# A change to a kernel

A Trainium2 kernel in raw Bass. Each change is traced through the code before it is run; then its result is given, and at the end why.

## The inputs

From the reference program:

~~~python
kernel_name = 'mk_metaformer_d2_conv_nchw1024_r4_f7f9a3'
~~~

The reference program's inputs, by name, type and shape:

~~~text
x: float32 [32, 256, 14, 14]
L0_conv_c1_centroids: float32 [64, 16, 4]
L0_conv_c1_lut: float32 [64, 16, 64]
L0_conv_c1_invt: float32 []
L0_conv_c2_centroids: float32 [64, 16, 9]
L0_conv_c2_lut: float32 [64, 16, 64]
L0_conv_c2_invt: float32 []
L0_conv_c3_centroids: float32 [16, 16, 4]
L0_conv_c3_lut: float32 [16, 16, 256]
L0_conv_c3_invt: float32 []
L0_conv_bn1_g: float32 [64]
L0_conv_bn1_b: float32 [64]
L0_conv_bn2_g: float32 [64]
L0_conv_bn2_b: float32 [64]
L0_conv_bn3_g: float32 [256]
L0_conv_bn3_b: float32 [256]
L0_ffn_router_w: float32 [32, 256]
L0_ffn_expert_weights: float32 [32, 256, 256]
L1_conv_W1: float32 [8, 16, 256]
L1_conv_b1: float32 [8, 16]
L1_conv_W2: float32 [8, 256, 16]
L1_conv_b2: float32 [8, 256]
L1_conv_Wg: float32 [8, 256]
L1_conv_bg: float32 [8]
L1_ffn_Wm: float32 [256, 256]
L1_ffn_bm: float32 [256]
L1_ffn_expert_emb: float32 [32, 16]
L1_ffn_W1: float32 [16, 32, 128]
L1_ffn_b1: float32 [16, 128]
L1_ffn_W2: float32 [16, 128, 32]
L1_ffn_b2: float32 [16, 32]
L1_ffn_Wo: float32 [256, 256]
L1_ffn_bo: float32 [256]
~~~

## The kernel

This version passes the check below. Parts that the changes do not touch are left out, as marked.

~~~python
from contextlib import ExitStack
import concourse.bass as bass
from concourse import mybir
F32 = mybir.dt.float32
F32R = mybir.dt.float32r
U32 = mybir.dt.uint32
ALU = mybir.AluOpType
ACT = mybir.ActivationFunctionType
AX = mybir.AxisListType
B, C, HH = 32, 256, 14
HW = HH * HH
IMGS = 2
CH = IMGS * HW
T = B // IMGS
SUB = 98
NSUB = CH // SUB
# ... lines 17 to 21 left out
NH, NE, HD, HID = 8, 16, 32, 128
NEG = -3.0e38
EPS_LN_C, EPS_LN_T = 1e-6, 1e-5
def wait(eng, sem, value):
    if not (isinstance(value, int) and value <= 0):
        eng.wait_ge(sem, value)
def staged(eng, front, back, count=T, slots=1, late=None):
# ... lines 29 to 46 left out
def build(nc, x, c1T, c2T, c3T, invts, lut1, lut2, lut3, bn1, bn2, bn3, routerT, w_moe,
          se_w1T, se_b1, se_w2T, se_b2, se_wgT, se_bg, wm, bm, emb, w1, b1, w2, b2, wo, bo, out):
    with ExitStack() as ctx:
        def sb(name, shape, dt=F32):
            return ctx.enter_context(nc.sbuf_tensor(name, shape, dt))
        def sem(name):
            return nc.alloc_semaphore(name=name)
# ... lines 54 to 122 left out
        s_zero, s_zf = sem("s_zero"), sem("s_zf")
# ... lines 124 to 126 left out
        s_const = sem("s_const")
        s_go = sem("s_go")
# ... lines 129 to 141 left out
        s_set = sem("s_set")
        s_iota = sem("s_iota")
        s_inv, s_cen = sem("s_inv"), [sem(f"s_cen{i}") for i in range(3)]
        s_lut = [sem(f"s_lut{i}") for i in range(3)]
# ... lines 146 to 245 left out
        class Centroids:
            def __init__(self, sb2, name, which, KP, blocks, per, groups, mask, bank):
# ... lines 248 to 258 left out
                self.small, self.w, self.cs, self.hi, self.ind = (sem(f"{name}_{x}") for x in ("small", "w", "cs", "hi", "ind"))
# ... lines 260 to 284 left out
            def indices(self, eng):
                ps = self.ps.rearrange("p (g c) -> p g c", g=self.groups)
                eng.wait_ge(self.cs, 1)
                eng.tensor_copy(self.c_hi, ps).then_inc(self.hi, 1)
                eng.wait_ge(self.hi, 1)
                eng.tensor_tensor(self.c_lo, ps, self.c_hi.bitcast(F32), ALU.subtract).then_inc(self.hi, 1)
                eng.scalar_tensor_tensor(out=self.c_tm, in0=self.c_hi.bitcast(F32), scalar=row16[:, 0:1],
                                         in1=b_sel[:, 0:self.groups], op0=ALU.mult, op1=ALU.add).then_inc(self.hi, 1)
                eng.wait_ge(self.hi, 3)
                eng.scalar_tensor_tensor(out=self.ind_w[:], in0=self.c_lo, scalar=row17[:, 0:1],
                                         in1=self.c_tm, op0=ALU.mult, op1=ALU.add).then_inc(self.ind, 1)
        class Norm:
            def __init__(self, name, eps, bank=None):
                self.eps = eps
                self.bank = psM[:] if bank is None else bank
                self.mean, self.dev, self.sqr, self.var, self.log, self.rstd, self.done = (
                    sem(f"{name}_{x}") for x in ("mean", "dev", "sqr", "var", "log", "rstd", "done"))
# ... lines 302 to 326 left out
        def bn_coefs(name, halves, P, gb):
            s = sem(f"{name}_bn")
# ... lines 329 to 353 left out
        def amm8(name, first, KP, which, lut_s, blocks, mask, Y, SR):
            per = 64 // blocks
            with phase() as c2:
# ... lines 357 to 378 left out
                S = {x: sem(f"{name}_{x}") for x in (
                    "wr", "one", "full", "frow", "xsum", "mean", "dev", "sqr", "sqs", "var", "ln", "rstd", "nrm", "vr", "nsc", "max",
                    "tr", "nmt", "sc", "exp", "z", "lz", "rec", "bc", "mul", "look", "lut", "out", "st")}
                ld = [sem(f"{name}_ld{u}") for u in range(3)]
# ... lines 383 to 691 left out
        def bn_pairs(name, gb):
            s = sem(f"{name}_bn")
# ... lines 694 to 724 left out
        s_pad0, s_pad, s_padst = sem("s_pad0"), sem("s_pad"), [sem(f"s_padst{q}") for q in range(PQ)]
# ... lines 726 to 748 left out
        with phase() as c2:
# ... lines 750 to 762 left out
            S = {x: sem(f"c_{x}") for x in (
# ... lines 764 to 837 left out
                                mm = eng.matmul(ps4[:, i, 0:HALF], b_sel[p:p + 32, 0], rzb[p:p + 32], start=True, stop=True)
                            mm.then_inc(S["bc"], 1)
                        if live(f):
                            wait(eng, S["max"], (f + 1) * NSUB)
                            for sub in range(NSUB):
                                mm = eng.transpose(psN[:, 0, sub * SUB:(sub + 1) * SUB], nm[:, sub], ident[0:SUB, 0:SUB])
                            mm.then_inc(S["tr"], 1)
                        if live(m):
                            wait(eng, S["exp"], m + 1)
                            wait(eng, S["max"], min(m + 2, T) * NSUB)
                            for i in range(4):
                                p = 32 * (2 * (i % 2) + i // 2)
                                mm = eng.matmul(psN[p:p + 32, 1, 0:HALF], z_sel[:, 2], exs[:, m % 2, i], start=True, stop=True,
                                                tile_position=(0, p))
                            mm.then_inc(S["z"], 1)
                @block.vector
                def _(eng):
                    def negmax(f, b):
                        wait(eng, S["nsc"], f * 2 + b + 1)
                        if b == 0:
                            wait(eng, S["tr"], f)
                        for h in range(2):
                            eng.tensor_reduce(nm[:, 2 * b + h, 64 * b:64 * b + 64].rearrange("p (j x) -> p j x", j=2)[:, :, 0:8],
                                              psN[0:SUB, b, h * 256:(h + 1) * 256].rearrange("p (j c k) -> p j c k", j=2, k=KC), AX.X,
                                              ALU.max, negate=True).then_inc(S["max"], 1)
                    def statistics(t):
                        wait(eng, S["out"], t + 1)
                        for o in range(2):
                            eng.bn_stats(stats[:, o, t], OUT[:, o, t])
                    K.scale(eng)
                    K.spread(eng)
                    eng.wait_ge(K.w, 2)
                    eng.tensor_copy(wb_r[:], wb.rearrange("p a k -> p (a k)")).then_inc(S["wr"], 1)
                    eng.tensor_copy(cb_r[:], cb.rearrange("p a k -> p (a k)")).then_inc(S["wr"], 1)
                    eng.wait_ge(S["one"], 2)
                    for s in range(T + 5):
                        f, l = s - 1, s - 3
                        if live(f):
                            negmax(f, 0)
                            negmax(f, 1)
                        if f == 0:
                            K.indices(eng)
                        if live(l):
                            wait(eng, S["bc"], l + 1)
                            wait(eng, S["lut"], l)
                            eng.tensor_tensor(at4[:], exs[:, l % 2], ps4[:, :, 0:HALF], ALU.mult).then_inc(S["mul"], 1)
                        if live(l - 2):
                            statistics(l - 2)
                @block.scalar
                def _(eng):
                    for s in range(T + 4):
                        n, f, m, l = s, s - 1, s - 2, s - 3
                        if live(m):
                            wait(eng, S["sc"], m + 1)
                            wait(eng, S["mul"], m - 1)
                            eng.activation(exs[:, m % 2], ps4[:, :, 0:HALF], ACT.Exp).then_inc(S["exp"], 1)
                        if live(n):
                            wait(eng, S["sc"], n - 2)
                            wait(eng, S["yr"], n - 2)
                            eng.activation(y[:, n % 3], YB[:, n], ACT.Relu, bias=bnb[:, 0:1], scale=bns[:, 0:1]).then_inc(S["y"], 1)
                        if live(l - 1):
                            wait(eng, S["lut"], l)
                            eng.activation(OUT[:, :, l - 1], psMO[:, :, 0:CH], ACT.Copy).then_inc(S["out"], 1)
                        if live(f):
                            wait(eng, S["tr"], f + 1)
                            eng.activation(nmT[:], psN[:, 0, 0:CH], ACT.Copy).then_inc(S["nmt"], 1)
                        if live(m):
                            wait(eng, S["z"], m + 1)
                            eng.activation(rzb[:], psN[:, 1, 0:HALF], ACT.Ln).then_inc(S["lz"], 1)
                            wait(eng, S["lz"], m + 1)
                            eng.activation(rzb[:], rzb[:], ACT.Exp, scale=-1.0).then_inc(S["rec"], 1)
# ... lines 909 to 915 stand in the diff
        q_wb = [sem(f"q_wb{a}") for a in range(3)]
        q_st = [sem(f"q_st{a}") for a in range(2)]
        w1_r = sb("w1_r", [128, NE, HID], F32R)
        b1_s = sb("b1_s", [HID, NE])
        b2_s = sb("b2_s", [128, 4])
        bo_s = sb("bo_s", [128, 2])
        foldm = sb("fold", [128, HD])
        rs16 = sb("rs16", [SUB, 6, NSUB * NH])
        rev16 = sb("rev16", [SUB, NE])
        rev_i = sb("rev_i", [SUB, NE], U32)
        wts = sb("wts", [128, CH])
        d_ctx = phase()
        def sbd(name, shape, dt=F32):
            return d_ctx.enter_context(nc.sbuf_tensor(name, shape, dt))
        w_moe_s = BIG
        SLOT = sbd("SLOT", [SUB, NT, 2], U32)
        P12 = sbd("P12", [SUB, NT, 2])
        EID = sbd("EID", [1, TILES], U32)
        GC = 2
        NGR = T // GC
        GS = GC * NSUB
        XB = 5
        r_ctx = ExitStack()
        def sbr(name, shape, dt=F32):
            return r_ctx.enter_context(nc.sbuf_tensor(name, shape, dt))
        router_s = sbr("router_s", [128, 2, E0])
        before = sbr("before", [SUB, SUB])
        before_r = sbr("before_r", [SUB, SUB], F32R)
        iota_i = sbr("iota_i", [SUB, E0 + TILES + 1], U32)
        rev = sbr("rev", [SUB, E0])
        tiles_f = sbr("tiles_f", [E0, TILES])
        expert_f = sbr("expert_f", [E0, 1])
        xnb = sbr("xnb", [SUB, XB, NSUB, C])
        dl = sbr("dl", [SUB, GS, E0])
        exa = sbr("exa", [SUB, GS, E0])
        am = sbr("am", [SUB, GS, E0])
        sc2 = sbr("sc2", [SUB, GS, E0])
        MK = sbr("MK", [SUB, 2, GS, E0])
        MS = sbr("MS", [SUB, GS, E0], F32R)
        MM = sbr("MM", [SUB, 2, GS, E0])
        mx = sbr("mx", [SUB, 6, GS])
        sl = sbr("sl", [SUB, 2, GS])
        rows_s = sbr("rows_s", [SUB, 2, E0])
        st = sbr("st", [E0, 2, 3])
        col = sbr("col", [E0, 8])
        vec = sbr("vec", [E0, 3])
        rhs_n = sbr("rhs_n", [E0, E0])
        rhs_v = sbr("rhs_v", [E0, 3, E0])
        owned = sbr("owned", [E0, TILES])
        pre = [at[:], rz[:]]
        psL, psP = psN[:, 0], psN[:, 1]
        tot_ps, nb_ps, rows_ps = psP[0:E0, 480:481], psP[0:E0, 481:482], psP[0:SUB, 288:288 + 2 * E0]
        D = {k: sem(f"d_{k}") for k in ("w", "set", "const", "pre", "relu", "x1", "mean", "dev", "sqr", "var", "log", "rstd", "nrm",
                                        "tr", "lgd", "ev", "dl", "exp", "top", "e2", "mask", "tot", "rank", "rhsn", "nb", "rhsv", "rows",
                                        "rowv", "slot", "own", "eid", "chain", "wm")}
        d_ld = [sem(f"d_ld{u}") for u in range(2)]
        d_sc = [sem(f"d_sc{b}") for b in range(XB)]
        def freed_by(e):
            last = 0
            for h in range(2):
                lo, hi = max(512 * e, T * CH * h), min(512 * e + 512, T * CH * (h + 1))
                if lo < hi:
                    last = max(last, (hi - 1 - T * CH * h) // CH + 1)
            return last
        def of_chunk(t):
            return V[:, :, t]
        with nc.Block() as block:
            @block.sync
            def _(eng):
                eng.dma_start(router_s[:], routerT.rearrange("(h p) e -> p h e", p=128)).then_inc(D["w"], 16)
                todo = sorted(range(E0), key=lambda e: (freed_by(e), e))
                def weights(chunks):
                    while todo and freed_by(todo[0]) <= chunks:
# ... lines 989 to 1000 left out
            def _(eng):
                eng.memset(before[:], 1.0).then_inc(D["set"], 1)
# ... lines 1003 to 1006 left out
                eng.memset(owned[:], 0.0).then_inc(D["set"], 1)
                eng.wait_ge(D["set"], 2)
                eng.affine_select(out=before[:], in_=before[:], compare_op=ALU.is_ge, fill=0.0, base=-1,
                                  pattern=[[1, SUB]], channel_multiplier=-1).then_inc(D["set"], 1)
# ... lines 1011 to 1013 left out
                eng.wait_ge(D["set"], 3)
# ... lines 1015 to 1272 left out
        X = {k: sem(f"x_{k}") for k in ("tr", "ev", "mm", "y")}
        x_ld = [sem(f"x_ld{u}") for u in range(2)]
        x_st = [sem(f"x_st{u}") for u in range(2)]
# ... lines 1276 to 1329 left out
        RT2 = 16
        EARLY = 2
# ... lines 1332 to 1338 left out
        def route_tile(r, i):
            if r < EARLY:
                return early_tile(2 + r % 2) if i == EXP else early[i]
            return rt[:, i + r % 2 if i == EXP else i]
        GATE_STORES = []
        for r in range(T):
            cuts = [r * CH] + [c for c in range(0, NTOK, UT) if r * CH < c < (r + 1) * CH] + [(r + 1) * CH]
            GATE_STORES.append([(a // UT, a % UT, a - r * CH, b - a) for a, b in zip(cuts, cuts[1:])])
        def stored_gates(r):
            return 16 * sum(len(s) for s in GATE_STORES[:r])
        def gates_ps(use):
            return ps4[:, 3, 64:64 + CH] if use < EARLY else psY[use % 2]
        def route(eng, r, steps):
# ... lines 1352 to 1355 left out
            for i in steps:
                if i == 0:
                    wait(eng, q_ex[r % 2], (r // 2 + 1) * 16)
                wait(eng, Q["rt"], r * RT2 + i)
# ... lines 1360 to 1366 left out
                    m = eng.tensor_tensor(L(EQ), L(EQ), revb, ALU.mult)
                if i in (4, 11):
                    m = eng.tensor_reduce(S_(2 if i == 4 else 3), L(EQ), AX.X, ALU.max)
                if i in (5, 12):
                    m = eng.tensor_tensor(L(M1 if i == 5 else M2), L(EQ), many(2 if i == 5 else 3), ALU.is_equal)
                if i == 6:
                    m = eng.reciprocal(S_(5), S_(4))
                if i == 7:
                    m = eng.scalar_tensor_tensor(out=L(L2), in0=L(M1), scalar=NEG, in1=L(EXP), op0=ALU.mult, op1=ALU.add)
                if i == 8:
                    m = eng.tensor_reduce(S_(1), L(L2), AX.X, ALU.max)
                if i == 13:
                    m = eng.tensor_tensor(L(M2), L(M1), L(M2), ALU.add)
                if i == 14:
                    m = eng.tensor_tensor(L(M2), L(EXP), L(M2), ALU.mult)
                if i == 15:
                    m = eng.tensor_tensor(L(M1), L(M2), many(5), ALU.mult)
                m.then_inc(Q["rt"], 1)
        def route_load(eng, r):
            wait(eng, Q["rt"], (r - 1) * RT2)
            eng.dma_start(route_tile(r, EXP).rearrange("p s e -> p (s e)"), ex_d.ap()[r]).then_inc(q_ex[r % 2], 16)
        def route_pe(eng, r, use):
            wait(eng, Q["rt"], (r + 1) * RT2)
            wait(eng, Q["got"], use if r < EARLY else use - 1)
            for s in range(NSUB):
                m = eng.transpose(gates_ps(use)[:, s * SUB:(s + 1) * SUB],
                                  route_tile(r, M1)[:, s * NH:(s + 1) * NH].rearrange("p h e -> p (h e)"), ident[0:SUB, 0:SUB])
            m.then_inc(Q["put"], 1)
        def route_copy(eng, r, use):
            wait(eng, Q["put"], use + 1)
            wait(eng, q_wst, stored_gates(r))
            eng.tensor_copy(wts[:], gates_ps(use)[:, 0:CH]).then_inc(Q["got"], 1)
        def route_store(eng, r, use):
            wait(eng, Q["got"], use + 1)
            for c, at_, off, n in GATE_STORES[r]:
                eng.dma_start(wt_d.ap()[c].rearrange("h e n -> (h e) n")[:, at_:at_ + n], wts[:, off:off + n]).then_inc(q_wst, 16)
        H = {k: sem(f"h_{k}") for k in ("w", "set", "scl", "w0", "y", "tr", "x2", "mean1", "dev1", "sq1", "var1", "log1", "rstd1", "n1",
                                        "ys", "gate", "max", "gexp", "hid", "div", "gtr", "gt", "bc", "mul", "w2", "sgx", "sig", "x3",
                                        "mean2", "dev2", "sq2", "var2", "log2", "rstd2", "n2", "lin", "hs", "hi", "lo", "lgd", "mx", "dl", "exp")}
        GB = 3
        h_g = [sem(f"h_g{b}") for b in range(GB)]
        f_hst = sem("f_hst")
        f_wst = [sem(f"f_wst{u}") for u in range(2)]
        hs_d = nc.dram_tensor("hs_d", [2, C, T * CH], F32)
        wt_d = nc.dram_tensor("wt_d", [-(-(T * CH) // 256), NH, NE, 256], F32)
        ex_d = nc.dram_tensor("ex_d", [T, SUB, NSUB * NH * NE], F32)
        HE = NH * NE
        SE_E = 8
        SC = sbd("SC", [128, T, 2, IMGS])
        gath = sbd("gath", [SUB, GB, NSUB * 2, C])
        yn = sbd("yn", [SUB, 2, NSUB, C])
        w1t = sbd("w1t", [128, 2, 128])
        wgt = sbd("wgt", [128, 2, SE_E])
        w2t = sbd("w2t", [128, C])
        b1t = sbd("b1t", [128, 1])
        b2t = sbd("b2t", [SE_E, C])
        bgt = sbd("bgt", [1, SE_E])
        gate = sbd("gate", [IMGS, 2, SE_E])
        gs = sbd("gs", [IMGS, 3])
        gT = sbd("gT", [SE_E, IMGS])
        hid = sbd("hid", [128, IMGS])
        sg = sbd("sg", [128, 2, IMGS])
        wm_s = sbd("wm_s", [128, 2, C])
        bm_s = sbd("bm_s", [128, 2])
        embd = sbd("embd", [128, 4, NE])
        dlf = sbd("dlf", [SUB, NSUB * NH, NE])
        exf = sbd("exf", [SUB, 2, NSUB * NH, NE])
        mxf = sbd("mxf", [SUB, NSUB * NH])
        hs = BIG[:, 2 * T * CH:2 * T * CH + 4 * CH].rearrange("p (u h c) -> p u h c", u=2, h=2)
        hs_r = xs.bitcast(F32R)
        sq2, rs2 = ex, at[:, 0]
# ... lines 1438 to 1445 stand in the diff
            return row.unsqueeze(1).to_broadcast([128, 2, CH])
        with nc.Block() as block:
            @block.sync
            def _(eng):
                for dst, src in ((w1t[:], se_w1T.rearrange("(h p) e -> p h e", p=128)), (wgt[:], se_wgT.rearrange("(h p) e -> p h e", p=128)),
                                 (w2t[:], se_w2T), (b1t[:], se_b1), (b2t[:], se_b2), (bgt[:], se_bg),
                                 (wm_s[:], wm.rearrange("(h p) e -> p h e", p=128)), (bm_s[:], bm)):
                    eng.dma_start(dst, src).then_inc(H["w"], 16)
                eng.wait_ge(H["set"], 1)
                for q in range(4):
                    eng.dma_start(embd[32 * q:32 * q + 32, q], emb).then_inc(H["w"], 16)
                for q in range(4):
                    eng.dma_start(w1_s[32 * q:32 * q + 32], w1).then_inc(Q["w"], 16)
                eng.dma_start(b1_s[:], b1).then_inc(Q["w"], 16)
                eng.dma_start(b2_s[:], b2).then_inc(Q["w"], 16)
                eng.dma_start(bo_s[:], bo).then_inc(Q["w"], 16)
                for c in range(T):
                    wait(eng, H["lo"], c + 1)
                    for i in range(2):
                        eng.dma_start(hs_d.ap()[i].rearrange("(h p) (t c) -> t p h c", h=2, t=T)[c], hs_r[:, i].bitcast(F32)).then_inc(f_hst, 16)
                    wait(eng, H["exp"], c + 1)
                    eng.dma_start(ex_d.ap()[c], exf[:, c % 2].rearrange("p s e -> p (s e)")).then_inc(f_wst[c % 2], 16)
                    if 2 <= c < 2 + EARLY:
# ... lines 1469 to 1481 stand in the diff
                eng.iota(rev_i[:], pattern=[[-1, NE]], base=NE, channel_multiplier=0).then_inc(Q["set"], 1)
                eng.wait_ge(Q["set"], 1)
                eng.tensor_copy(rev16[:], rev_i[:]).then_inc(Q["set"], 1)
                eng.memset(foldm[:], 0.0).then_inc(Q["set"], 1)
                for r in range(4):
                    eng.wait_ge(Q["set"], r + 3)
                    eng.affine_select(out=foldm[:], in_=foldm[:], compare_op=ALU.not_equal, fill=1.0,
                                      base=-32 * r, pattern=[[-1, HD]], channel_multiplier=1).then_inc(Q["set"], 1)
                def gather(c):
                    wait(eng, H["w0"], c - GB + 1)
                    wait(eng, H["y"], 2 * (c - GB + 1))
                    for s in range(NSUB):
                        for j in range(2):
                            eng.indirect_dma_start(gath[:, c % GB, 2 * s + j], None, yg_d.ap(),
                                                   bass.IndirectOffsetOnAxis(ap=SLOT[:, c * NSUB + s, j:j + 1], axis=0)).then_inc(h_g[c % GB], 16)
                def split(c):
                    wait(eng, H["hs"], c + 1)
                    wait(eng, f_hst, c * 32)
                    eng.tensor_copy(hs_r[:, 0], hs[:, c % 2]).then_inc(H["hi"], 1)
                    wait(eng, H["hi"], c + 1)
                    eng.tensor_tensor(hs_r[:, 1], hs[:, c % 2], hs_r[:, 0].bitcast(F32), ALU.subtract).then_inc(H["lo"], 1)
                LEAD = 8
                for c in range(T + LEAD):
                    if live(c):
                        gather(c)
                    if live(c - LEAD):
                        split(c - LEAD)
            @block.vector
            def _(eng):
                def weigh_second(c):
                    wait(eng, h_g[c % GB], (c // GB + 1) * 16 * NSUB * 2)
                    wait(eng, H["w0"], c + 1)
                    for s in range(NSUB):
                        m = eng.scalar_tensor_tensor(out=yn[:, c % 2, s], in0=gath[:, c % GB, 2 * s + 1],
                                                     scalar=P12[:, c * NSUB + s, 1:2], in1=yn[:, c % 2, s],
                                                     op0=ALU.mult, op1=ALU.add)
                        if s % 2 == 1:
                            m.then_inc(H["y"], 1)
                def add_experts(c):
                    wait(eng, H["tr"], c + 1)
                    eng.tensor_tensor(V[:, :, c], V[:, :, c], psN[:, :, 0:CH], ALU.add).then_inc(H["x2"], 1)
                def deviation_1(c):
                    wait(eng, H["mean1"], c + 1)
                    eng.tensor_tensor(OUT[:, :, c], V[:, :, c], both(psM[:, 0:CH]), ALU.subtract).then_inc(H["dev1"], 1)
                def normalise_1(c):
                    wait(eng, H["rstd1"], c + 1)
                    eng.tensor_tensor(OUT[:, :, c], OUT[:, :, c], both(rs[:]), ALU.mult).then_inc(H["n1"], 1)
                    wait(eng, H["n1"], c + 1)
                    eng.tensor_reduce(YS[:, c], OUT[:, :, c].rearrange("p h (b w) -> p h b w", b=IMGS), AX.X, ALU.add).then_inc(H["ys"], 1)
                def gate_max(c):
                    wait(eng, H["gate"], c + 1)
                    eng.tensor_reduce(gs[:, 0:1], gate_ps, AX.X, ALU.max, negate=True).then_inc(H["max"], 1)
                def gate_share(c):
                    wait(eng, H["gexp"], c + 1)
                    eng.reciprocal(gs[:, 2:3], gs[:, 1:2]).then_inc(H["div"], 1)
                    wait(eng, H["div"], 2 * c + 1)
                    eng.tensor_scalar(gate[:, 1], gate[:, 0], gs[:, 2:3], None, ALU.mult).then_inc(H["div"], 1)
                def gate_hidden(c):
                    wait(eng, H["bc"], c + 1)
                    wait(eng, H["hid"], c + 1)
                    eng.tensor_tensor(hid[:], hid[:], bc_ps, ALU.mult).then_inc(H["mul"], 1)
                def excite(c):
                    wait(eng, H["sgx"], c + 1)
                    eng.tensor_scalar(sg[:], sg[:], 1.0, None, ALU.add).then_inc(H["sig"], 1)
                    wait(eng, H["sig"], 2 * c + 1)
                    eng.reciprocal(SC[:, c], sg[:]).then_inc(H["sig"], 1)
                    wait(eng, H["sig"], 2 * c + 2)
                    for h in range(2):
                        for b in range(IMGS):
                            w_ = slice(b * HW, (b + 1) * HW)
                            m = eng.scalar_tensor_tensor(out=V[:, h, c, w_], in0=OUT[:, h, c, w_], scalar=SC[:, c, h, b:b + 1],
# ... lines 1553 to 1572 left out
                for s in range(1, T + 7):
# ... lines 1574 to 1595 left out
                    if s == 3:
                        eng.wait_ge(Q["w"], 7 * 16)
                        eng.tensor_copy(w1_r[:], w1_s[:]).then_inc(Q["hi"], 1)
                    if s in (4, 5):
                        eng.wait_ge(Q["hi"], 1)
                        rows = slice(32 if s == 4 else 96, 64 if s == 4 else 128)
                        eng.tensor_tensor(w1_r[rows], w1_s[rows], w1_r[rows].bitcast(F32), ALU.subtract).then_inc(Q["hi"], 1)
                        eng.wait_ge(Q["set"], 2)
                    if s in EARLY_STEPS:
                        r, steps = EARLY_STEPS[s]
                        route(eng, r, steps)
                        if steps[-1] == RT2 - 1:
                            route_copy(eng, r, r)
            @block.scalar
            def _(eng):
# ... lines 1611 to 1650 left out
                def sigmoid_exp(c):
                    wait(eng, H["w2"], c + 1)
# ... lines 1653 to 1681 left out
            def _(eng):
# ... lines 1683 to 1729 left out
                def gate_out(c):
# ... lines 1731 to 1735 left out
                    m.then_inc(H["w2"], 1)
                def linear(c):
                    wait(eng, H["n2"], c + 1)
                    wait(eng, H["hs"], c)
                    for m_ in range(2):
                        for h in range(2):
                            m = eng.matmul(ps4[:, m_, 0:CH], wm_s[:, h, m_ * 128:(m_ + 1) * 128], vv[:, c % 2, h],
                                           start=(h == 0), stop=(h == 1))
                    m.then_inc(H["lin"], 1)
                def logits(c):
                    wait(eng, H["hs"], c + 1)
                    wait(eng, H["dl"], c)
                    for s in range(NSUB):
                        for m_ in range(2):
                            dst = psL[:, s * HE + m_ * 64:s * HE + m_ * 64 + 64]
                            m = eng.matmul(dst, hs[:, c % 2, m_, s * SUB:(s + 1) * SUB],
                                           embd[:].rearrange("p a e -> p (a e)"), start=True, stop=True)
                    m.then_inc(H["lgd"], 1)
                eng.wait_ge(H["w"], 16 * 12)
                eng.wait_ge(H["scl"], 1)
                for s in range(1, T + 7):
                    if live(s - 2):
                        mean_1(s - 2)
                    if live(s - 6):
                        linear(s - 6)
                    if live(s - 2):
                        wait(eng, H["dev1"], s - 1)
                    if live(s - 4):
                        gate_out(s - 4)
                    if live(s - 2):
                        variance_1(s - 2)
                    if live(s - 3):
                        gate_in(s - 3)
                    if live(s - 1):
                        turn(s - 1)
                    if live(s - 5):
                        variance_2(s - 5)
                    if live(s - 3):
                        gate_turn(s - 3)
                    if live(s - 6):
                        logits(s - 6)
                    if live(s - 3):
                        gate_spread(s - 3)
                    if live(s - 4):
                        mean_2(s - 4)
                    if s in EARLY_STEPS:
                        r, steps = EARLY_STEPS[s]
                        if steps[-1] == RT2 - 1:
                            route_pe(eng, r, r)
        d_ctx.close()
        BLK = 512
        UNITS = [(UT * (w // 2), UT, 4 * (w % 2), 4) for w in range(2 * (NTOK // UT))]
        UNITS.append((NTOK // UT * UT, NTOK % UT, 0, NH))
        NU = len(UNITS)
        NG = 4 * NU
        NB = 2
        PARTS = [(c * UT, min(UT, NTOK - c * UT)) for c in range(-(-NTOK // UT))]
        hid = BIG[:, 0:16 * BLK].rearrange("p (m c) -> p m c", m=8)
        gacc = BIG[:, 16 * BLK:20 * BLK].rearrange("p (a c) -> p a c", a=2)
        gsum = BIG[:, 20 * BLK:24 * BLK].rearrange("p (a c) -> p a c", a=2)
        wb = BIG[:, 24 * BLK:30 * BLK].rearrange("p (a c) -> p a c", a=3)
        fin = BIG[:, 30 * BLK:30 * BLK + 2 * UT].rearrange("p (a c) -> p a c", a=2)
        comb = ex[:].rearrange("p h c -> p (h c)")[:, 0:2 * UT].rearrange("p (a c) -> p a c", a=2)
        w2_s = sb("w2_s", [HID, NE, HD])
        wo_s = sb("wo_s", [128, 2, C])
        x_r = sb("x_r", [128, 2, NB * BLK], F32R)
        ps_ctx.close()
        psA = [ctx.enter_context(nc.psum_tensor(f"psA{a}", [128, NB * BLK], F32)) for a in range(3)]
        psY = [ctx.enter_context(nc.psum_tensor(f"psY{a}", [128, BLK], F32)) for a in range(2)]
        rt = sb("rt", [SUB, 6, NSUB * NH, NE])
        FOLD = {4 * w + 6: w for w in range(NU)}
        LAST = {8 * c + 11 + m_: (c, m_) for c in range(len(PARTS) - 1) for m_ in range(2)}
# ... lines 1808 to 1817 stand in the diff
            for i in range(RT2):
                STEPS.setdefault(over + i * PACE // RT2, []).append((r, i))
        SLOTS = 4 * NU + 5
        EXTRAS, EXTRA_USE, BLOCK_USE, uses = {}, {}, {}, EARLY
        for k in range(SLOTS):
            EXTRAS[k] = [kind for kind, table in (("last", LAST), ("route", ROUTE), ("fold", FOLD)) if k in table]
            for kind in EXTRAS[k]:
                EXTRA_USE[kind, k] = uses
                uses += 1
# ... lines 1827 to 1832 stand in the diff
        for tok, n in PARTS:
            cuts = [tok] + [c for c in range(0, NTOK, HW) if tok < c < tok + n] + [tok + n]
            STORES.append([(a // HW, a % HW, a - tok, b - a) for a, b in zip(cuts, cuts[1:])])
        def stored(c):
            return 16 * sum(len(s) for s in STORES[:c])
        def tokens(c):
            tok, n = PARTS[c]
            return V[:].rearrange("p h t c -> p h (t c)")[:, :, tok:tok + n]
        def heads_load(eng, w):
            wait(eng, Q["mm1"], 16 * (w - 1))
            tok, n, head, heads = UNITS[w]
            for r in range(4):
                eng.dma_start(x_r[32 * r:32 * r + 32, w % 2, 0:heads * n].bitcast(F32).rearrange("p (q c) -> p q c", q=heads),
                              hs_d.ap()[r // 2, 32 * head:32 * (head + heads), tok:tok + n].rearrange(
                                  "(q p) c -> p q c", q=heads)).then_inc(q_stk[w % 2], 16)
        def gates_load(eng, g):
            wait(eng, Q["got"], done_group(g - 3))
            tok, n, head, heads = UNITS[g // 4]
            for e in range(4):
                src = wt_d.ap()[tok // UT, head:head + heads, g % 4 * 4 + e, 0:n]
                eng.dma_start(wb[32 * e:32 * e + 32, g % 3].rearrange("p (q c) -> p q c", q=heads),
                              src.partition_broadcast(32)).then_inc(q_wb[g % 3], 16)
        with nc.Block() as block:
# ... lines 1856 to 1862 stand in the diff
                for k in range(SLOTS):
                    if k % 4 == 0 and k // 4 + 1 < NU:
                        heads_load(eng, k // 4 + 1)
                    for r in LOADS.get(k, ()):
                        route_load(eng, r)
                    if k in ROUTE:
                        route_store(eng, ROUTE[k], EXTRA_USE["route", k])
                    if k + 2 < NG:
                        wait(eng, q_wst, stored_gates(sum(need <= k + 2 for need in NEEDED)))
                        gates_load(eng, k + 2)
                    if k in LAST:
                        c, m_ = LAST[k]
                        wait(eng, Q["got"], EXTRA_USE["last", k] + 1)
                        for image, at_, off, n in STORES[c]:
                            eng.dma_start(out[image, m_ * 128:(m_ + 1) * 128, at_:at_ + n],
                                          fin[:, m_, off:off + n]).then_inc(q_st[m_], 16)
                for m_ in range(2):
                    eng.wait_ge(q_st[m_], stored(len(PARTS)))
            @block.gpsimd
            def _(eng):
                for w in range(NU):
                    for g in range(1, 4):
                        a = 3 * w + g - 1
                        wait(eng, Q["got"], done_group(4 * w + g))
                        wait(eng, Q["acc"], a)
                        eng.tensor_tensor(gacc[:, w % 2], gacc[:, w % 2], gsum[:, a % 2], ALU.add).then_inc(Q["acc"], 1)
            @block.tensor
            def _(eng):
                def first(m):
                    w = m // 16
                    if m % 16 == 0:
                        wait(eng, q_stk[w % 2], (w // 2 + 1) * 64)
                    wait(eng, Q["gel"], m - 2)
                    for b in range(NB):
                        mm = eng.matmul(psA[m % 3][:, b * BLK:(b + 1) * BLK], w1_r[:, m % 16],
                                        x_r[:, w % 2, b * BLK:(b + 1) * BLK], start=True, stop=True)
                    mm.then_inc(Q["mm1"], 1)
                def second(g, b):
                    use = BLOCK_USE[g, b]
                    wait(eng, Q["gel"], 4 * g + 4)
                    wait(eng, Q["got"], use - 1)
                    for e in range(4):
                        mm = eng.matmul(psY[use % 2][32 * e:32 * e + 32, :], w2_s[:, g % 4 * 4 + e],
                                        hid[:, (4 * g + e) % 8, b * BLK:(b + 1) * BLK], start=True, stop=True,
                                        tile_position=(0, 32 * e))
                    mm.then_inc(Q["put"], 1)
                def fold(w, use):
                    tok, n, head, heads = UNITS[w]
                    wait(eng, Q["acc"], 3 * w + 3)
                    wait(eng, Q["got"], use - 1)
                    for q in range(heads):
                        mm = eng.matmul(psY[use % 2][q % 4 * 32:q % 4 * 32 + 32, q // 4 * n:(q // 4 + 1) * n], foldm[:],
                                        gacc[:, w % 2, q * n:(q + 1) * n], start=True, stop=True,
                                        tile_position=(0, q % 4 * 32))
                    mm.then_inc(Q["put"], 1)
                def last(c, m_, use):
                    n = PARTS[c][1]
                    wait(eng, Q["got"], max(use - 1, EXTRA_USE["fold", 4 * min(2 * c + 1, NU - 1) + 6] + 1))
                    for h in range(2):
                        mm = eng.matmul(psY[use % 2][:, 0:n], wo_s[:, h, m_ * 128:(m_ + 1) * 128], comb[:, h, 0:n],
                                        start=(h == 0), stop=(h == 1))
# ... lines 1924 to 1930 stand in the diff
                        if e == 0 and "last" in EXTRAS[k]:
                            last(*LAST[k], EXTRA_USE["last", k])
                        if e == 0 and "route" in EXTRAS[k]:
                            route_pe(eng, ROUTE[k], EXTRA_USE["route", k])
# ... lines 1935 to 1941 stand in the diff
                eng.preload_act_table_set("gelu_and_others")
                for m in range(4 * NG):
                    if m % 4 == 0:
                        wait(eng, Q["put"], done_group(m // 4 - 2))
                    wait(eng, Q["mm1"], m + 1)
                    eng.activation(hid[:, m % 8], psA[m % 3][:], ACT.Gelu,
                                   bias=b1_s[:, m % 16:m % 16 + 1]).then_inc(Q["gel"], 1)
            @block.vector
            def _(eng):
                def weigh(g, b):
                    use = BLOCK_USE[g, b]
                    w = g // 4
                    if b == 0:
                        wait(eng, q_wb[g % 3], (g // 3 + 1) * 64)
                    if g % 4 == 0:
                        dst = gacc[:, w % 2, b * BLK:(b + 1) * BLK]
                        if b == 0 and w > 1:
                            wait(eng, Q["put"], EXTRA_USE["fold", 4 * w - 2] + 1)
                    else:
                        a = 3 * w + g % 4 - 1
                        dst = gsum[:, a % 2, b * BLK:(b + 1) * BLK]
                        if b == 0:
                            wait(eng, Q["acc"], a - 1)
                    wait(eng, Q["put"], use + 1)
                    eng.scalar_tensor_tensor(out=dst, in0=psY[use % 2][:], scalar=b2_s[:, g % 4:g % 4 + 1],
                                             in1=wb[:, g % 3, b * BLK:(b + 1) * BLK], op0=ALU.add,
                                             op1=ALU.mult).then_inc(Q["got"], 1)
                def combine(w, use):
                    tok, n, head, heads = UNITS[w]
                    wait(eng, Q["put"], use + 1)
                    dst = comb[:, 0:2, 0:n] if heads == NH else comb[:, w % 2, 0:n]
                    src = psY[use % 2][:, 0:2 * n].rearrange("p (a c) -> p a c", a=2) if heads == NH else psY[use % 2][:, 0:n]
                    eng.tensor_copy(dst, src).then_inc(Q["got"], 1)
                def finish(c, m_, use):
                    n = PARTS[c][1]
                    wait(eng, Q["put"], use + 1)
                    wait(eng, q_st[m_], stored(c))
                    eng.scalar_tensor_tensor(out=fin[:, m_, 0:n], in0=psY[use % 2][:, 0:n], scalar=bo_s[:, m_:m_ + 1],
                                             in1=tokens(c)[:, m_], op0=ALU.add, op1=ALU.add).then_inc(Q["got"], 1)
                for k in range(SLOTS):
                    if "last" in EXTRAS[k]:
                        finish(*LAST[k], EXTRA_USE["last", k])
                    if "route" in EXTRAS[k]:
                        route_copy(eng, ROUTE[k], EXTRA_USE["route", k])
                    if "fold" in EXTRAS[k]:
                        combine(FOLD[k], EXTRA_USE["fold", k])
                    for b in range(NB if 0 < k <= NG else 0):
                        weigh(k - 1, b)
                    for r, i in STEPS.get(k, ()):
                        route(eng, r, (i,))
def arrays(i):
    import numpy as np
    a = {k: np.asarray(v) for k, v in i.items()}
    ac = np.ascontiguousarray
    r = {}
    r["x"] = a["x"].reshape(B, C, HW)
    r["c1T"] = ac(a["L0_conv_c1_centroids"].transpose(0, 2, 1)).reshape(C, KC)
    r["c2T"] = ac(a["L0_conv_c2_centroids"].reshape(8, 8, KC, 9).transpose(1, 3, 0, 2)).reshape(72, 8, KC)
    r["c3T"] = ac(a["L0_conv_c3_centroids"].transpose(0, 2, 1)).reshape(WID, KC)
    r["invts"] = np.stack([a[f"L0_conv_c{n}_invt"].reshape(()) for n in (1, 2, 3)]).reshape(1, 3)
    r["lut1"] = a["L0_conv_c1_lut"].reshape(-1, WID)
    r["lut2"] = a["L0_conv_c2_lut"].reshape(-1, WID)
    r["lut3"] = a["L0_conv_c3_lut"].reshape(-1, C)
    for n in (1, 2, 3):
        r[f"bn{n}"] = np.stack([a[f"L0_conv_bn{n}_g"], a[f"L0_conv_bn{n}_b"]], 1)
    r["routerT"] = ac(a["L0_ffn_router_w"].T)
    r["w_moe"] = a["L0_ffn_expert_weights"]
    r["se_w1T"] = ac(a["L1_conv_W1"].reshape(128, C).T)
    r["se_b1"] = a["L1_conv_b1"].reshape(128, 1)
    r["se_w2T"] = ac(a["L1_conv_W2"].transpose(0, 2, 1)).reshape(128, C)
    r["se_b2"] = a["L1_conv_b2"]
# ... lines 2013 to 2019 left out
    r["w2"] = ac(a["L1_ffn_W2"].transpose(1, 0, 2))
    r["b2"] = ac(a["L1_ffn_b2"].reshape(4, 4 * HD).T)
    r["wo"] = a["L1_ffn_Wo"]
    r["bo"] = ac(a["L1_ffn_bo"].reshape(2, 128).T)
    return r
def kernel(**inputs):
# ... lines 2026 to 2031 left out
    args = [nc.dram_tensor(k, v.shape, _mybir.dt.from_np(v.dtype), kind="ExternalInput").ap() for k, v in ins.items()]
    args.append(nc.dram_tensor("out", (B, C, HW), _mybir.dt.float32, kind="ExternalOutput").ap())
# ... lines 2034 to 2036 left out
~~~

## The check

Each version is built for the chip and then run in the instruction-level simulator with its race detector on. The run must end, and the outputs must be finite and agree with the reference within bounds. A version can fail by a data race, a semaphore race, a deadlock, NaN or inf, wrong values, a read of memory that it has not written, or a refusal by the build. The simulator fills memory that was never written with NaN and refuses most reads of bytes that still belong to an earlier tile.

## Change 1, to the kernel above

~~~diff
--- before.py
+++ after.py
@@ -909,7 +909,7 @@
         bn_coefs("c", 2, 128, gb3)
         NT = T * NSUB
         yg_d = nc.dram_tensor("yg_d", [TILES * ROWS, C], F32)
-        Q = {k: sem(f"q_{k}") for k in ("w", "wo", "set", "hi", "mm1", "gel", "put", "got", "acc", "rt")}
+        Q = {k: sem(f"q_{k}") for k in ("w", "w2", "wo", "set", "hi", "mm1", "gel", "put", "got", "acc", "rt")}
         q_wst = sem("q_wst")
         q_ex = [sem(f"q_ex{a}") for a in range(2)]
         q_stk = [sem(f"q_stk{a}") for a in range(2)]
@@ -1438,8 +1438,7 @@
         psL, psE = ps4[0:SUB, 2], ps4[:, 3]
         gate_ps, hid_ps, gt_ps, bc_ps = psE[0:IMGS, 0:SE_E], psE[:, 16:16 + IMGS], psE[0:SE_E, 32:32 + IMGS], psE[:, 48:48 + IMGS]
         sg_ps = psM[:, 448:448 + 2 * IMGS]
-        EARLY_STEPS = {T - 1: (0, range(0, 2)), T: (0, range(2, 4)), T + 1: (0, range(4, 8)), T + 2: (0, range(8, 12)),
-                       T + 3: (0, range(12, 16)), T + 4: (1, range(0, 5)), T + 5: (1, range(5, 10)), T + 6: (1, range(10, 16))}
+        EARLY_STEPS = {9 + r * 6 + i // 3: (r, range(i, min(i + 3, RT2))) for r in range(EARLY) for i in range(0, RT2, 3)}
         def live(c):
             return 0 <= c < T
         def both(row):
@@ -1469,13 +1468,13 @@
                         eng.wait_ge(f_wst[c % 2], 16)
                         eng.wait_ge(Q["hi"], 3)
                         eng.dma_start(route_tile(c - 2, EXP).rearrange("p s e -> p (s e)"), ex_d.ap()[c - 2]).then_inc(q_ex[c % 2], 16)
-                    if c == T - 1:
-                        route_store(eng, 0, 0)
+                    if c in (9, 15):
+                        r = c // 15
+                        wait(eng, q_wst, stored_gates(r))
+                        route_store(eng, r, r)
                 eng.wait_ge(f_hst, T * 32)
                 for u in range(2):
                     eng.wait_ge(f_wst[u], T // 2 * 16)
-                eng.wait_ge(q_wst, stored_gates(1))
-                route_store(eng, 1, 1)
             @block.gpsimd
             def _(eng):
                 eng.memset(embd[:], 0.0).then_inc(H["set"], 1)
@@ -1808,10 +1807,12 @@
         LAST.update({4 * NU + 3 + m_: (len(PARTS) - 1, m_) for m_ in range(2)})
         NEEDED = [8 * ((CH * r) // UT) for r in range(T)]
         ROUTE, STEPS, LOADS = {}, {}, {}
-        PACE = 12
+        PACE = 11
         over = 4 * NU
         for r in reversed(range(EARLY, T)):
             over = min(over, NEEDED[r] - 6)
+            while over + 2 in FOLD or over + 2 in LAST:
+                over -= 1
             ROUTE[over + 2] = r
             over -= PACE
             LOADS[over - 2] = [r]
@@ -1827,6 +1828,8 @@
             for b in range(NB if 0 < k <= NG else 0):
                 BLOCK_USE[k - 1, b] = uses
                 uses += 1
+        def apart(k):
+            return not EXTRAS[k] or (EXTRAS[k] == ["fold"] and k + 1 not in LAST)
         def done_group(g):
             return BLOCK_USE[g, NB - 1] + 1 if g >= 0 else 0
         STORES = []
@@ -1856,7 +1859,7 @@
             @block.sync
             def _(eng):
                 heads_load(eng, 0)
-                eng.dma_start(w2_s[:], w2).then_inc(Q["wo"], 16)
+                eng.dma_start(w2_s[:], w2).then_inc(Q["w2"], 16)
                 gates_load(eng, 0)
                 gates_load(eng, 1)
                 eng.dma_start(wo_s[:], wo.rearrange("(h p) e -> p h e", p=128)).then_inc(Q["wo"], 16)
@@ -1924,7 +1927,9 @@
                     mm.then_inc(Q["put"], 1)
                 for k in range(SLOTS):
                     if k == 1:
-                        eng.wait_ge(Q["wo"], 32)
+                        eng.wait_ge(Q["w2"], 16)
+                    if k == min(LAST):
+                        eng.wait_ge(Q["wo"], 16)
                     for e in range(4):
                         if k < NG:
                             first(4 * k + e)
@@ -1935,7 +1940,7 @@
                         if e == 2 and "fold" in EXTRAS[k]:
                             fold(FOLD[k], EXTRA_USE["fold", k])
                         for b in range(NB if 0 < k <= NG else 0):
-                            if e == (2 + b if EXTRAS[k] in ([], ["fold"]) else 2):
+                            if e == (2 + b if apart(k) else 2):
                                 second(k - 1, b)
             @block.scalar
             def _(eng):
~~~

### Trace

1. The diff, hunk by hunk.
 - Q gains "w2", one more semaphore.
 - EARLY_STEPS moves the two early routes to other vector and PE steps (rs16, the early tiles, ps4 bank 3, wts).
 - Sync issues route_store for r = 0 and 1 at c = 9 and 15 (q_wst, wt_d).
 - PACE goes from 12 to 11, and a while loop moves `over` off FOLD and LAST slots (ROUTE, STEPS, LOADS).
 - `apart(k)` is new, and replaces the test in the PE loop.
 - The w2_s load increments Q["w2"].
 - PE waits Q["w2"] at k = 1 and Q["wo"] at min(LAST).

2. Semaphore Q["w2"]. `eng.dma_start(w2_s[:], w2).then_inc(Q["w2"], 16)` is its only increment printed, and `eng.wait_ge(Q["w2"], 16)` asks for the full 16. Q["wo"] now has only the wo_s load, and its wait is 16. The first use of w2_s is second(0, b) at k = 1, after the wait. The first use of wo_s is last(0, 0) at k = 11 = min(LAST), and the wait stands before the e loop. Both close.

3. Early steps in numbers. T = 16, RT2 = 16. For r = 0, i = 0, 3, ..., 15 gives s = 9..14; for r = 1, s = 15..20. The loops run s = 1..22, so every step runs. Route 0 ends at s = 14 with range(15, 16), so `steps[-1] == RT2 - 1` holds there and, for r = 1, at s = 20.

4. Can vector at s = 9 wait on something behind itself? route(0, 0) waits q_ex[0] ≥ 16. Sync loads that tile at c = 2, after H["lo"] ≥ 3, H["exp"] ≥ 3 and f_wst[0] ≥ 16. split(2) follows gather(10), which needs H["y"] ≥ 16, that is weigh_second(7). PE's turn(7) is at s = 8, so chunk 7 belongs to step 8 or earlier. logits(2) is at PE s = 8, so its softmax can stand on vector at s = 8 or 9, ahead of the route at the end of the body. The exact scalar position of exp(2) is left out, so nothing printed shows a cycle.

5. Bank question: gates_ps(0) is `ps4[:, 3, 64:64 + CH]`, and gate_ps, hid_ps, gt_ps and bc_ps are in the same bank. At s = 14 the gate work of chunk 11 is live, where previously route_pe began at s = 19. PE issues route_pe after gate_spread(11) and waits Q["rt"] ≥ 16, the end of vector's step 14. Vector then stands at route_copy until Q["put"] ≥ 1, so its own reads of the bank cannot meet the transposes. PE's next write to the bank is gate_in(12) at s = 15, behind `wait(eng, H["dev1"], s - 1)`, value 14. deviation_1(13) waits mean_1(13), done by PE in step 15 after route_pe, and chunk 13's dev1 in vector order follows route_copy(0). So the copy's read precedes that write. The scalar reads of chunk 11 are in lines left out; gate_spread already writes the bank ahead of route_pe.

6. Store order. GATE_STORES[0] covers columns 0..392 with a cut at 256: two stores, 32. At c = 9, route_store(0) waits Q["got"] ≥ 1, given at vector s = 14; exp(9) comes later than that, as logits(9) is at s = 15. route_copy(1) at s = 20 waits q_wst ≥ 32, which sync can issue once exp(9) is done. At c = 15 the wait at 32 stands before the three stores of r = 1, so no foreign increment can meet it. This closes.

7. PE order with `apart`. BLOCK_USE numbers extras of a slot first, then blocks b = 0, 1. For EXTRAS[k] == ["fold"], fold runs at e == 2 before second(k-1, 0), then second(k-1, 1) at e = 3, in the same order as the uses. For a fold slot with k + 1 in LAST, both blocks go at e = 2 after the fold. The order agrees with vector's: fold, then weigh 0 and 1.

8. The schedule. NTOK is T * CH = 6272, and UT is 256 as in wt_d's last dimension; NU = 49, NG = 196. FOLD keys are 4w + 6 (2 mod 4, from 6). LAST keys are 3 and 4 mod 8 from 11, and 199, 200. NEEDED is 24, 32, 48 for r = 2, 3, 4, up to 168, 176 for r = 14, 15.
 - r = 15: min(196, 170) = 170. 172 and 171 are in LAST and 170 in FOLD; 169 is free, so over = 167, ROUTE[169] = 15, then over = 156 and LOADS[154].
 - r = 14: min(156, 162) = 156. 158 is in FOLD, 157 is free, over = 155, then 144.
 - From here each route costs 12: one slot off the fold, then 11. Values after each are 132 (r = 13), 120, 108, 96, 84, 72, 60, 48, 36 (r = 5), 24 (r = 4). NEEDED[r] - 6 never binds, for example 50 against 48 at r = 5.
 - r = 3: min(24, 26) = 24. 26 is a fold, 25 free, over = 23, ROUTE[25] = 3, over = 12, LOADS[10] = [3].
 - r = 2: min(12, 18) = 12. 14 is a fold (w = 2), 13 is free, over = 11, ROUTE[13] = 2, over = 0, LOADS[-2] = [2].

9. Is key -2 ever read? Sync does `for r in LOADS.get(k, ()):` under `for k in range(SLOTS)`, with k = 0..200. The dictionary does not wrap, so route_load(2) is never issued. Before the loop sync issues heads_load(0), w2_s, gates_load(0), gates_load(1) and wo_s, all printed, and no route load. The former numbers settle it: with PACE 12 and no loop, over went 170, 158, ..., 26, 14, then 2, giving LOADS[0] = [2]. The load is lost through the new numbers.

10. The consequence. STEPS has (2, 0) at k = 0 (0 + 0 * 11 // 16). Vector runs route(eng, 2, (0,)), which does `wait(eng, q_ex[0], (2 // 2 + 1) * 16)`, that is 32. q_ex[0] has had 16, from the early load of r = 0; the next even load, r = 4, is keyed LOADS[22]. route_load(4) waits `Q["rt"]` ≥ 3 * 16 = 48, while Q["rt"] stands at 32 and only vector raises it. Vector never leaves slot 0, so weigh(0, 0) gives no Q["got"], PE stops at its use - 1 waits, and sync stops in gates_load or the store of route 2.

11. Weighing. The early PSUM sharing of step 5 and the unseen scalar order of step 4 are only possible risks. The missing load of route 2 follows from printed arithmetic and holds on every schedule. The forecast is that the last block hangs, with vector waiting for q_ex[0] to reach 32.

Verdict before the run: it deadlocks (chance of passing: 3 in 100).

### Result

The version deadlocked.

~~~text
DeadlockException: Deadlock detected!
simulate(): machine quiescent with 27 timeline(s) still parked — deadlock:
  Core 0: DVE waits for SP, SP waits for DVE.
  The program has branches, so an instruction said to be still to come may never run.
  Core 0: DVE is stuck at I-21941 (EventSemaphore, just before kernel.py:1361): q_ex0 (Sem134) is 16 and must be >= 32. SP I-12982 (DMACopy, kernel.py:1387) would add 16, but comes 135 instructions after I-12815, where SP is stuck; 5 more instructions would add to it.
  Core 0: SP is stuck at I-12815 (DMACopy, kernel.py:1856): q_got (S
~~~

## Trying a fix

Steps 8 to 10 found it: `LOADS[over - 2] = [r]` gives key -2 for r = 2. The message matches: DVE has q_ex0 at 16, needs 32; SP waits on q_got, its line cut. A repair must issue that load in a real slot, no later than slot 0.

~~~diff
--- before.py
+++ after.py
@@ -1816,5 +1816,5 @@
             ROUTE[over + 2] = r
             over -= PACE
-            LOADS[over - 2] = [r]
+            LOADS[max(over - 2, 0)] = [r]
             for i in range(RT2):
                 STEPS.setdefault(over + i * PACE // RT2, []).append((r, i))
~~~

Slot 0 now issues route_load(2), whose wait Q["rt"] ≥ 16 was met in the previous block, before any sync wait on vector's Q["got"]. Vector's first route step then sees q_ex[0] = 32. Only r = 2 is clamped, so no key collides with LOADS[10], and later loads keep their slots. The lead of two slots shrinks to none, which the semaphore covers. The remaining risk is a race in the unexecuted slots, from PACE 11 or the new PE order. Chance of passing: 90 in 100.

The patched version passed the check.

The run confirms that issuing the load at key 0 ends the hang and that the rest of the last block passes; the patched version was not run on a chip. The patch cures the fault and keeps the whole change, giving up only route 2's lead of two slots. The cause's "no later than slot 0" is false: at k = 1 sync still calls route_load before gates_load(3), its first blocking wait, so key 1 would serve too. No hunk was tested alone.

## Why change 1 failed

The deciding rule is from the code: a wait needs an issued increment, and `LOADS.get(k, ())` issues only what is filed under a key that k reaches. Before the change, PACE 12 without the `while` loop ended at over = 2 and key 0. A chip would hang too, since the Trainium skill's page on debugging hangs names unsatisfiable semaphore waits as a cause (not run).

The trace in hindsight. Steps 8 to 10 decided it, and they hold: the slot arithmetic, the key that no k reaches, and the wait that no issued load can meet.

Step 10 left sync's stop open between "gates_load or the store of route 2". The message puts it in a DMACopy waiting on q_got, and the count puts it at gates_load(3) at k = 1, which waits for 4 while Q["got"] stays at 2; the store sits at slot 13.

UT = 256 was inferred from wt_d's last dimension, as its definition is left out. Steps 4 and 5 rested partly on left-out scalar and vector lines. The failing run reached the last block, so no deadlock lay there, and the patched version passed the whole check, so it reported no race there either.

To carry over. When a change shifts slots computed by counting back from the end, run the recurrence to its last entry and check that every table key still falls inside the range the consuming loop reads. A dictionary accepts a key below zero, and a loop that counts up from zero never reads that entry; no error is raised.
